# Weight unfolding moved from GpSimd to the Vector engine, early V evictions on ScalarE, and the last chunk's output projection split into an early and a final part

A Trainium2 kernel in raw Bass for eight cores, reviewed for correctness before it was run.

## The reference

~~~python
import numpy as np
import jax
import jax.numpy as jnp
def _softmax(x, axis=-1):
    return jax.nn.softmax(x, axis=axis)
def _gelu(x):
    return jax.nn.gelu(x, approximate=True)
def _silu(x):
    return jax.nn.silu(x)
def _sigmoid(x):
    return jax.nn.sigmoid(x)
def _layernorm(x, axis=-1, eps=1e-5):
    m = jnp.mean(x, axis=axis, keepdims=True)
    v = jnp.var(x, axis=axis, keepdims=True)
    return (x - m) / jnp.sqrt(v + eps)
def _scatter_add(tgt, idx, src, axis=0):
    return tgt.at[idx].add(src)
def _segment_sum(src, seg, n):
    return jax.ops.segment_sum(src, seg, n)
kernel_name = 'mk_prb_d1_jaxref_1024_7d342d'
def setup_inputs(seed: int = 0):
    np.random.seed(seed)
    _w = jnp.asarray
    def _L0_attn_setup():
        import jax, jax.numpy as jnp
        import numpy as np
        _PAIRS = [(0, 1), (0, 2), (0, 3), (1, 2), (1, 3), (2, 3)]
        _J6 = jnp.array([[0, 0, 0, 0, 0, 1], [0, 0, 0, 0, -1, 0], [0, 0, 0, 1, 0, 0], [0, 0, 1, 0, 0, 0], [0, -1, 0, 0, 0, 0], [1, 0, 0, 0, 0, 0]], dtype=jnp.float32)
        _SCALE = 6.0 ** (-0.5)
        def exterior(p1, p2):
            parts = [p1[..., i] * p2[..., j] - p1[..., j] * p2[..., i] for i, j in _PAIRS]
            L = jnp.stack(parts, axis=-1)
            n = jnp.maximum(jnp.linalg.norm(L, axis=-1, keepdims=True), 1e-12)
            return L / n
        key = jax.random.key(seed)
        ks = jax.random.split(key, 9)
        B, T, D, H = (2, 2048, 1024, 16)
        s = D ** (-0.5)
        return {'x': jax.random.normal(ks[0], (B, T, D), dtype=jnp.float32), 'W1_q': jax.random.normal(ks[1], (4 * H, D), dtype=jnp.float32) * s, 'W2_q': jax.random.normal(ks[2], (4 * H, D), dtype=jnp.float32) * s, 'W1_k': jax.random.normal(ks[3], (4 * H, D), dtype=jnp.float32) * s, 'W2_k': jax.random.normal(ks[4], (4 * H, D), dtype=jnp.float32) * s, 'W_v': jax.random.normal(ks[5], (D, D), dtype=jnp.float32) * s, 'b_v': jnp.zeros((D,), dtype=jnp.float32), 'W_out': jax.random.normal(ks[6], (D, D), dtype=jnp.float32) * s, 'b_out': jnp.zeros((D,), dtype=jnp.float32)}
    _L0_attn_in = _L0_attn_setup()
    def _L0_ffn_setup():
        import jax, jax.numpy as jnp
        import numpy as np
        OUT_FEATURES = 512
        IN_FEATURES = 512
        def _unfold_tt(G1, G2):
            W = jnp.einsum('abcd,cefg->abefdg', G1, G2)
            return W.reshape(OUT_FEATURES, IN_FEATURES)
        key = jax.random.key(seed)
        ks = jax.random.split(key, 5)
        std = np.sqrt(2.0 / IN_FEATURES).astype(np.float32)
        x = jax.random.normal(ks[0], (8, 4096, 2 * IN_FEATURES), dtype=jnp.float32)
        G1_R = jax.random.uniform(ks[1], (1, 32, 4, 32), jnp.float32, -std, std)
        G2_R = jax.random.uniform(ks[2], (4, 16, 1, 16), jnp.float32, -std, std)
        G1_I = jax.random.uniform(ks[3], (1, 32, 4, 32), jnp.float32, -std, std)
        G2_I = jax.random.uniform(ks[4], (4, 16, 1, 16), jnp.float32, -std, std)
        bias_real = jnp.zeros((OUT_FEATURES,), jnp.float32)
        bias_imag = jnp.zeros((OUT_FEATURES,), jnp.float32)
        return {'x': x, 'G1_R': G1_R, 'G2_R': G2_R, 'G1_I': G1_I, 'G2_I': G2_I, 'bias_real': bias_real, 'bias_imag': bias_imag}
    _L0_ffn_in = _L0_ffn_setup()
    _d = {
        "L0_attn_x": _L0_attn_in["x"],
        "L0_attn_W1_q": _L0_attn_in["W1_q"],
        "L0_attn_W2_q": _L0_attn_in["W2_q"],
        "L0_attn_W1_k": _L0_attn_in["W1_k"],
        "L0_attn_W2_k": _L0_attn_in["W2_k"],
        "L0_attn_W_v": _L0_attn_in["W_v"],
        "L0_attn_b_v": _L0_attn_in["b_v"],
        "L0_attn_W_out": _L0_attn_in["W_out"],
        "L0_attn_b_out": _L0_attn_in["b_out"],
        "L0_ffn_G1_R": _L0_ffn_in["G1_R"],
        "L0_ffn_G2_R": _L0_ffn_in["G2_R"],
        "L0_ffn_G1_I": _L0_ffn_in["G1_I"],
        "L0_ffn_G2_I": _L0_ffn_in["G2_I"],
        "L0_ffn_bias_real": _L0_ffn_in["bias_real"],
        "L0_ffn_bias_imag": _L0_ffn_in["bias_imag"],
    }
    _x0 = _d["L0_attn_x"]
    _d["L0_attn_x"] = jax.random.normal(jax.random.fold_in(jax.random.key(seed), 1), (32, 2048, 1024), dtype=_x0.dtype)
    del _x0
    return _d
def reference(L0_attn_x, L0_attn_W1_q, L0_attn_W2_q, L0_attn_W1_k, L0_attn_W2_k, L0_attn_W_v, L0_attn_b_v, L0_attn_W_out, L0_attn_b_out, L0_ffn_G1_R, L0_ffn_G2_R, L0_ffn_G1_I, L0_ffn_G2_I, L0_ffn_bias_real, L0_ffn_bias_imag):
    def _L0_attn_ref(x, W1_q, W2_q, W1_k, W2_k, W_v, b_v, W_out, b_out):
        import jax, jax.numpy as jnp
        import numpy as np
        _PAIRS = [(0, 1), (0, 2), (0, 3), (1, 2), (1, 3), (2, 3)]
        _J6 = jnp.array([[0, 0, 0, 0, 0, 1], [0, 0, 0, 0, -1, 0], [0, 0, 0, 1, 0, 0], [0, 0, 1, 0, 0, 0], [0, -1, 0, 0, 0, 0], [1, 0, 0, 0, 0, 0]], dtype=jnp.float32)
        _SCALE = 6.0 ** (-0.5)
        def exterior(p1, p2):
            parts = [p1[..., i] * p2[..., j] - p1[..., j] * p2[..., i] for i, j in _PAIRS]
            L = jnp.stack(parts, axis=-1)
            n = jnp.maximum(jnp.linalg.norm(L, axis=-1, keepdims=True), 1e-12)
            return L / n
        B, T, D = x.shape
        H = W1_q.shape[0] // 4
        d_head = D // H
        q1 = (x @ W1_q.T).reshape(B, T, H, 4)
        q2 = (x @ W2_q.T).reshape(B, T, H, 4)
        L_q = exterior(q1, q2)
        k1 = (x @ W1_k.T).reshape(B, T, H, 4)
        k2 = (x @ W2_k.T).reshape(B, T, H, 4)
        L_k = exterior(k1, k2)
        JL_k = L_k @ _J6.T
        scores = jnp.einsum('bqhc,bkhc->bhqk', L_q, JL_k) * _SCALE
        causal = jnp.tril(jnp.ones((T, T), dtype=bool))
        scores = jnp.where(causal, scores, -jnp.inf)
        attn = jax.nn.softmax(scores, axis=-1)
        v = (x @ W_v.T + b_v).reshape(B, T, H, d_head)
        out = jnp.einsum('bhqk,bkhd->bqhd', attn, v).reshape(B, T, D)
        return out @ W_out.T + b_out
    def _L0_ffn_ref(x, G1_R, G2_R, G1_I, G2_I, bias_real, bias_imag):
        import jax, jax.numpy as jnp
        import numpy as np
        OUT_FEATURES = 512
        IN_FEATURES = 512
        def _unfold_tt(G1, G2):
            W = jnp.einsum('abcd,cefg->abefdg', G1, G2)
            return W.reshape(OUT_FEATURES, IN_FEATURES)
        W_real = _unfold_tt(G1_R, G2_R)
        W_imag = _unfold_tt(G1_I, G2_I)
        x_real, x_imag = jnp.split(x, 2, axis=-1)
        out_real = x_real @ W_real.T - x_imag @ W_imag.T + bias_real
        out_imag = x_real @ W_imag.T + x_imag @ W_real.T + bias_imag
        return jnp.concatenate([out_real, out_imag], axis=-1)
    x = L0_attn_x
    xn = _layernorm(x, axis=-1)
    x = x + _L0_attn_ref(xn, L0_attn_W1_q, L0_attn_W2_q, L0_attn_W1_k, L0_attn_W2_k, L0_attn_W_v, L0_attn_b_v, L0_attn_W_out, L0_attn_b_out) + _L0_ffn_ref(xn, L0_ffn_G1_R, L0_ffn_G2_R, L0_ffn_G1_I, L0_ffn_G2_I, L0_ffn_bias_real, L0_ffn_bias_imag)
    return x
~~~

## The kernel before

This version passed the check below.

~~~python
import numpy as np
from collections import deque
from contextlib import ExitStack
import concourse.bass as bass
import concourse.mybir as mybir
from concourse.bass import AP
from concourse.bass_utils import run_bass_kernel_spmd
F32 = mybir.dt.float32
BF16 = mybir.dt.bfloat16
AF = mybir.ActivationFunctionType
OP = mybir.AluOpType
AX = mybir.AxisListType
NB = 4
T = 2048
D = 1024
H = 16
CH = 4
NCH = 4
RING = 20
SCALE = 6.0 ** (-0.5)
LN2 = 0.6931471805599453
COMP = [3, 2, 0, 1]
class Sem:
    def __init__(self, stack, nc, name):
        self.h = stack.enter_context(nc.semaphore(name))
        self.n = 0
        self.had = {}
    def inc(self, instr, k=1):
        instr.then_inc(self.h, k)
        self.n += k
        return self.n
    def wait(self, eng, n):
        if n > self.had.get(id(eng), 0):
            eng.wait_ge(self.h, n)
            self.had[id(eng)] = n
def view(t, off, dims, p0=0, np_=128):
    a = t[:]
    row = a.ap[0][0]
    return AP(a.tensor, a.offset + p0 * row + off, [[row, np_]] + [list(d) for d in dims])
def dview(a, off, dims):
    return AP(a.tensor, a.offset + off, [list(d) for d in dims])
def build(nb=NB):
    nc = bass.Bass("TRN2", target_bir_lowering=False, dynamic_dma_scratch_size=4096)
    def din(name, shape):
        return nc.dram_tensor(name, list(shape), F32, kind="ExternalInput").ap()
    x_d = din("x", [nb * T, D])
    wqk_d = din("wqkT", [D, 256])
    wv_d = din("wvT", [D, D])
    wo_d = din("woP", [D, D])
    bv_d = din("bvP", [128, 8])
    bout_d = din("bout", [D])
    bri_d = din("bri", [D])
    g1_d = din("g1x", [2, 32, 128])
    g2_d = din("g2x", [2, 16, 64])
    tri_d = din("c_tri", [128, 256])
    y_d = nc.dram_tensor("y", [nb * T, D], F32, kind="ExternalOutput").ap()
    st = ExitStack()
    def sb(name, cols, dtype):
        return st.enter_context(nc.sbuf_tensor(name, [128, cols], dtype))
    with st:
        wqk = sb("wqk", 8 * 256, BF16)
        wv = sb("wv", 8 * 1024, BF16)
        wo = sb("wo", 8 * 1024, BF16)
        wr = sb("wr", 4 * 512, BF16)
        wi = sb("wi", 4 * 512, BF16)
        wn = sb("wn", 4 * 512, BF16)
        xnT = [sb(f"xnT{i}", CH * 1024, BF16) for i in range(4)]
        vt = sb("vt", RING * 1024, BF16)
        fk = sb("fk", RING * 512, BF16)
        fq = [sb(f"fq{i}", 4 * 512, BF16) for i in range(2)]
        oT = [sb(f"oT{i}", 8 * 512, BF16) for i in range(2)]
        ex = [sb(f"ex{i}", 4 * 512, BF16) for i in range(3)]
        xst = [sb(f"xst{i}", D, F32) for i in range(3)]
        xb = [sb(f"xb{i}", D, F32) for i in range(2)]
        xnb = [sb(f"xnb{i}", D, BF16) for i in range(2)]
        fpad = sb("fpad", 2 * 1024, BF16)
        qks = sb("qks", 8 * 96, F32)
        ua = sb("ua", 4 * 96, F32)
        ub = sb("ub", 4 * 96, F32)
        n2 = sb("n2", 64, F32)
        rn = sb("rn", 64, F32)
        stat = [sb(f"stat{i}", 16, F32) for i in range(2)]
        rden = sb("rden", 512, F32)
        outb = sb("outb", D, F32)
        tri = sb("tri", 256, BF16)
        ones = sb("ones", 32, BF16)
        cvec = sb("cvec", 2, F32)
        bvs = sb("bvs", 8, F32)
        bvh = sb("bvh", 16, BF16)
        def ps(name, cols):
            return st.enter_context(nc.psum_tensor(name, [128, cols], F32))
        S = ps("S", 2048)
        OA = ps("OA", 512)
        OB = ps("OB", 512)
        DN = ps("DN", 512)
        F = ps("F", 512)
        def sem(name):
            return Sem(st, nc, "sem_" + name)
        tS, vS, sS, gS = sem("t"), sem("v"), sem("s"), sem("g")
        d_wqk, d_wo, d_c = sem("wqk"), sem("wo"), sem("c")
        d_wv = [sem(f"wv{i}") for i in range(2)]
        d_tri, d_g2, d_b = sem("tri"), sem("g2"), sem("b")
        d_x = [sem(f"x{i}") for i in range(3)]
        d_x0 = [sem(f"first{i}") for i in range(2 * CH)]
        d_xt = [sem(f"xt{i}") for i in range(2)]
        d_f = sem("f")
        d_xb = [sem(f"xb{i}") for i in range(2)]
        d_y = [sem(f"y{i}") for i in range(2)]
        TE, VE, SE, GE, SY = nc.tensor, nc.vector, nc.scalar, nc.gpsimd, nc.sync
        NT = nb * T // 128
        NC = NT // CH
        f_free = [None]
        x_in = {}
        x_used = {}
        xt_in = {}
        xnb_free = [None, None]
        xt_used = {}
        f_in = {}
        fpad_free = [None]
        v_in = {}
        o_in = {}
        o_used = {}
        q_used = [0, 0]
        kv_used = {}
        s_free = [0, 0]
        ex_free = [None, None, None]
        acc_free = [0, 0]
        xb_in = [0, 0]
        outb_in = [0]
        ffn_in = [0]
        def wait_for(eng, token):
            if token is not None:
                token[0].wait(eng, token[1])
        ident = tri[:, 128:256]
        d_tri.inc(GE.dma_start(tri[:], tri_d), 16)
        d_wqk.inc(GE.dma_start(view(wqk, 0, [[256, 8], [1, 256]]),
                               dview(wqk_d, 0, [[256, 128], [128 * 256, 8], [1, 256]])), 16)
        for half in range(2):
            for q in range(2):
                d_wv[half].inc(GE.dma_start(view(wv, q * 4096 + half * 512, [[1024, 4], [1, 512]]),
                                            dview(wv_d, q * 512 * 1024 + half * 512,
                                                  [[1024, 128], [128 * 1024, 4], [1, 512]])), 16)
        for q in range(4):
            d_wo.inc(GE.dma_start(view(wo, q * 2048, [[1024, 2], [1, 1024]]),
                                  dview(wo_d, q * 256 * 1024, [[1024, 128], [128 * 1024, 2], [1, 1024]])), 16)
        early = [xst[0][:], xst[1][:], xst[2][:], ex[0][:].bitcast(F32), ex[1][:].bitcast(F32),
                 ex[2][:].bitcast(F32), oT[0][:, 0:2048].bitcast(F32), oT[0][:, 2048:4096].bitcast(F32)]
        for t in range(2 * CH):
            x_in[t] = (d_x0[t], d_x0[t].inc(SY.dma_start(early[t], x_d[t * 128:(t + 1) * 128, :]), 16))
        fb = vt[:].bitcast(F32)
        G1O, G2O, TERM = 8 * 512, 8 * 512 + 1024, 8 * 512 + 1536
        def fview(off, dims):
            return dview(fb, off, [list(fb.ap[0])] + dims)
        for ri in range(2):
            for j in range(4):
                d_g2.inc(SY.dma_start(fview(G1O + (ri * 4 + j) * 128, [[1, 128]]),
                                      dview(g1_d[ri], j * 8 * 128, [[128, 8], [0, 16], [1, 128]])), 16)
            d_g2.inc(SY.dma_start(fview(G2O + ri * 64, [[1, 64]]),
                                  dview(g2_d[ri], 0, [[0, 8], [64, 16], [1, 64]])), 16)
        d_c.inc(SY.dma_start(bvs[:], bv_d), 16)
        vS.inc(VE.memset(cvec[:, 0:1], 1e-5))
        vS.inc(VE.memset(cvec[:, 1:2], 20 * LN2))
        vS.inc(VE.memset(ones[:], 1.0))
        vS.inc(VE.memset(fpad[:], 0.0))
        consts = vS.n
        def x_tile(t):
            return early[t] if t < 2 * CH else xst[t % 3][:]
        def load_x(t):
            s = t % 3
            vS.wait(SY, x_used[t - 3 if t >= 2 * CH + 3 else s])
            x_in[t] = (d_x[s], d_x[s].inc(SY.dma_start(xst[s][:], x_d[t * 128:(t + 1) * 128, :]), 16))
        def ln_stats(t):
            x, q = x_tile(t), stat[t % 2]
            wait_for(VE, x_in[t])
            vS.inc(VE.bn_stats(q[:, 0:6], x[:, 0:512]))
            vS.inc(VE.bn_stats(q[:, 6:12], x[:, 512:1024]))
            vS.wait(VE, vS.n)
            return vS.inc(VE.bn_aggr(q[:, 12:14], q[:, 0:12]))
        def ln_rstd(t, stats):
            q = stat[t % 2]
            vS.wait(SE, max(stats, consts))
            sS.inc(SE.activation(q[:, 14:15], q[:, 13:14], AF.Ln, bias=cvec[:, 0:1]))
            sS.wait(SE, sS.n)
            return sS.inc(SE.activation(q[:, 15:16], q[:, 14:15], AF.Exp, scale=-0.5))
        def ln_apply(t, rstd, on_pe=False):
            q, u = stat[t % 2], t % 2
            c = t // CH
            sS.wait(VE, rstd)
            wait_for(VE, xnb_free[u])
            x_used[t] = vS.inc(VE.tensor_scalar(xnb[u][:], x_tile(t), q[:, 12:13], q[:, 15:16],
                                                OP.subtract, OP.mult))
            if on_pe:
                transpose_x(t)
                return
            vS.wait(SY, x_used[t])
            if c >= 4:
                tS.wait(SY, xt_used[c - 4])
            dst = view(xnT[c % 4], (t % CH) * 1024, [[128, 8], [1, 128]])
            xt_in[t] = xnb_free[u] = (d_xt[u], d_xt[u].inc(SY.dma_start_transpose(dst, xnb[u][:]), 16))
        def transpose_pe(p, blocks):
            sS.wait(TE, s_free[p])
            d_tri.wait(TE, 16)
            for k, blk in enumerate(blocks):
                ins = TE.matmul(S[:, p * 1024 + k * 128:p * 1024 + (k + 1) * 128], blk, ident,
                                start=True, stop=True)
            return tS.inc(ins)
        def transpose_x(t):
            p, u = t % 2, t % 2
            vS.wait(TE, x_used[t])
            mm = transpose_pe(p, [xnb[u][:, k * 128:(k + 1) * 128] for k in range(8)])
            xnb_free[u] = (tS, mm)
            tS.wait(SE, mm)
            o = (t % CH) * 1024
            s_free[p] = sS.inc(SE.activation(xnT[t // CH][:, o:o + 1024], S[:, p * 1024:(p + 1) * 1024],
                                             AF.Copy))
            xt_in[t] = (sS, sS.n)
        def transpose_features(t0):
            for j in range(2):
                t, p = t0 + j, j
                mm = transpose_pe(p, [fpad[:, j * 1024 + k * 128:j * 1024 + (k + 1) * 128] for k in range(8)])
                tS.wait(SE, mm)
                sS.inc(SE.activation(view(fq[0], t * 128, [[512, 4], [1, 128]]),
                                     view(S, p * 1024, [[128, 4], [1, 128]]), AF.Copy))
                s_free[p] = sS.inc(SE.activation(fk[:, t * 512:t * 512 + 512],
                                                 S[:, p * 1024 + 512:(p + 1) * 1024], AF.Copy))
            fpad_free[0] = (tS, mm)
            f_in[t0 // 2] = (sS, sS.n)
        def xnT_of(t, kc):
            o = (t % CH) * 1024 + kc * 128
            return xnT[(t // CH) % 4][:, o:o + 128]
        def by_columns(lo, hi, stationary, moving, start, stop, bank=F):
            for j in range(4):
                ins = TE.matmul(bank[32 * j:32 * j + 32, lo:hi], stationary[:, 32 * j:32 * j + 32], moving,
                                start=start, stop=stop, tile_position=(0, 32 * j))
            return ins
        def evicted(token):
            f_free[0] = token
            background()
        def qk_products(c, p, bank=F):
            t0 = c * CH + 2 * p
            d_wqk.wait(TE, 16)
            for j in range(2):
                wait_for(TE, xt_in[t0 + j])
                for kc in range(8):
                    ins = by_columns(j * 256, (j + 1) * 256, xnT_of(t0 + j, kc),
                                     wqk[:, kc * 256:(kc + 1) * 256], kc == 0, kc == 7, bank)
                    if (j, kc) == (1, 7):
                        tS.inc(ins)
                    yield 0.5
        def qk_copy(mm, bank=F):
            tS.wait(VE, mm)
            vS.inc(VE.tensor_copy(view(qks, 0, [[96, 8], [1, 64]]), view(bank, 0, [[64, 8], [1, 64]])))
            return (vS, vS.inc(VE.tensor_copy(view(qks, 64, [[96, 8], [1, 32]]),
                                              view(bank, 16, [[64, 8], [1, 32]]))))
        def qk_unit(c, p):
            wait_for(TE, f_free[0])
            yield from qk_products(c, p)
            mm = tS.n
            while ext:
                ext.popleft()()
            token = qk_copy(mm)
            ext.extend(exterior_pieces(c * CH + 2 * p))
            evicted(token)
        def exterior_pieces(t0, on_pe=False):
            def plane(v, slot, n):
                return view(qks, v * 96 + slot * 16, [[192, 4], [1, n * 16]])
            def plane3(v, slot):
                return view(qks, v * 96 + slot * 16, [[192, 4], [16, 3], [1, 16]])
            def one3(v):
                return view(qks, v * 96, [[192, 4], [0, 3], [1, 16]])
            def first(t, half):
                return view(t, half * 48, [[96, 4], [1, 48]])
            def first3(t, half):
                return view(t, half * 48, [[96, 4], [16, 3], [1, 16]])
            def products():
                vS.wait(VE, f_tok)
                vS.inc(VE.tensor_tensor(first(ua, 0), plane(0, 2, 3), plane(1, 3, 3), OP.mult))
                vS.inc(VE.tensor_tensor(first(ub, 0), plane(0, 3, 3), plane(1, 2, 3), OP.mult))
                vS.inc(VE.tensor_tensor(first3(ua, 1), plane3(0, 1), one3(1), OP.mult))
                vS.inc(VE.tensor_tensor(first3(ub, 1), one3(0), plane3(1, 1), OP.mult))
            def squares():
                vS.wait(VE, vS.n)
                vS.inc(VE.tensor_tensor(ua[:], ua[:], ub[:], OP.subtract))
                vS.wait(VE, vS.n)
                vS.inc(VE.tensor_tensor(ub[:], ua[:], ua[:], OP.mult))
            got = []
            def norms():
                vS.wait(VE, vS.n)
                vS.inc(VE.tensor_reduce(view(n2, 0, [[16, 4], [1, 16]]),
                                        view(ub, 0, [[96, 4], [1, 16], [16, 6]]), AX.X, OP.add))
                vS.wait(VE, vS.n)
                vS.inc(VE.tensor_scalar(n2[:], n2[:], 1e-24, None, OP.max))
                got.append(vS.n)
            def rsqrt():
                vS.wait(SE, max(got[0], consts))
                sS.inc(SE.activation(rn[:], n2[:], AF.Ln, scale=2.0 ** 40))
                sS.wait(SE, sS.n)
                got.append(sS.inc(SE.activation(rn[:], rn[:], AF.Exp, scale=-0.5, bias=cvec[:, 1:2])))
            def scale():
                sS.wait(VE, got[1])
                wait_for(VE, fpad_free[0])
                def heads(off, n):
                    return (view(fpad, off, [[1024, 2], [32, 16], [1, n]]))
                def comps(off, n):
                    return view(ua, off, [[192, 2], [1, 16], [16, n]])
                def rnb(side, n):
                    return view(rn, side * 16, [[32, 2], [1, 16], [0, n]])
                vS.inc(VE.tensor_tensor(heads(0, 6), comps(0, 6), rnb(0, 6), OP.mult))
                vS.inc(VE.tensor_tensor(heads(512, 3), comps(96 + 48, 3), rnb(1, 3), OP.mult))
                vS.inc(VE.tensor_tensor(heads(515, 3), comps(96, 3), rnb(1, 3), OP.mult))
                c = t0 // CH
                if on_pe:
                    vS.wait(TE, vS.n)
                    transpose_features(t0)
                    return
                vS.wait(SY, vS.n)
                tS.wait(SY, q_used[c % 2])
                b = t0 // 16
                if b >= 1:
                    tS.wait(SY, kv_used[b - 1] if t0 % 16 >= CH else kv_used.get(b - 2, 0))
                for j in range(2):
                    t = t0 + j
                    d_f.inc(SY.dma_start_transpose(
                        view(fq[c % 2], (t % CH) * 128, [[512, 4], [1, 128]]),
                        fpad[:, j * 1024:j * 1024 + 512]), 16)
                    d_f.inc(SY.dma_start_transpose(
                        view(fk, (t % RING) * 512, [[128, 4], [1, 128]]),
                        fpad[:, j * 1024 + 512:j * 1024 + 1024]), 16)
                f_in[t0 // 2] = fpad_free[0] = (d_f, d_f.n)
            f_tok = vS.n
            def on_dve(piece):
                def run():
                    piece()
                    return True
                return run
            return [on_dve(products), on_dve(squares), on_dve(norms), rsqrt, on_dve(scale)]
        def v_unit(t, half, by_act=False):
            wait_for(TE, xt_in[t])
            d_wv[half].wait(TE, 32)
            wait_for(TE, f_free[0])
            for kc in range(8):
                ins = by_columns(0, 512, xnT_of(t, kc),
                                 wv[:, kc * 1024 + half * 512:kc * 1024 + half * 512 + 512],
                                 start=(kc == 0), stop=(kc == 7))
                if kc == 7:
                    tS.inc(ins)
                yield 1.0
            o = (t % RING) * 1024 + half * 512
            if by_act:
                tS.wait(SE, tS.n)
                f_free[0] = v_in[t, half] = (sS, sS.inc(SE.activation(vt[:, o:o + 512], F[:], AF.Copy)))
                return
            tS.wait(VE, tS.n)
            b = t // 16
            if b >= 1:
                tS.wait(VE, kv_used[b - 1] if t % 16 >= CH else kv_used.get(b - 2, 0))
            if t == 2 * CH:
                gS.wait(VE, ffn_in[0])
            v_in[t, half] = (vS, vS.inc(VE.tensor_copy(vt[:, o:o + 512], F[:])))
            evicted(v_in[t, half])
        def load_xb(t):
            s = t % 2
            d_y[s].wait(SY, 16 * (t // 2))
            if t < 2:
                vS.wait(SY, outb_in[0])
            d_xb[s].inc(SY.dma_start(xb[s][:], x_d[t * 128:(t + 1) * 128, :]), 16)
            d_xb[s].wait(GE, d_xb[s].n)
            vS.wait(GE, outb_in[0])
            for h in range(2):
                gS.inc(GE.tensor_tensor(xb[s][:, h * 512:(h + 1) * 512], xb[s][:, h * 512:(h + 1) * 512],
                                        outb[:, h * 512:(h + 1) * 512], OP.add))
            xb_in[s] = gS.n
        def out_unit(t, half):
            c, s = t // CH, t % 2
            gS.wait(TE, ffn_in[0])
            wait_for(TE, f_free[0])
            for kc in range(8):
                w = (wr, wi)[half] if kc < 4 else (wn, wr)[half]
                by_columns(0, 512, xnT_of(t, kc), w[:, (kc % 4) * 512:(kc % 4) * 512 + 512],
                           start=(kc == 0), stop=False)
                yield 1.0
            d_wo.wait(TE, 64)
            for gs in range(8):
                vS.wait(TE, o_in[c, gs // 2])
                o = gs * 512 + (t % CH) * 128
                ins = by_columns(0, 512, oT[c % 2][:, o:o + 128],
                                 wo[:, gs * 1024 + half * 512:gs * 1024 + half * 512 + 512],
                                 start=False, stop=(gs == 7))
                if gs == 7:
                    tS.inc(ins)
                yield 1.0
            tS.wait(VE, tS.n)
            xt_used[c] = o_used[c] = tS.n
            gS.wait(VE, xb_in[s])
            cols = slice(half * 512, half * 512 + 512)
            n = vS.inc(VE.tensor_tensor(xb[s][:, cols], F[:], xb[s][:, cols], OP.add))
            if half == 1:
                vS.wait(SY, vS.n)
                d_y[s].inc(SY.dma_start(y_d[t * 128:(t + 1) * 128, :], xb[s][:]), 16)
                if t + 2 < NT:
                    later.append(lambda: load_xb(t + 2))
            evicted((vS, n))
        def ffn_weights():
            d_g2.wait(GE, d_g2.n)
            for ri in range(2):
                for j in range(4):
                    for c in range(4):
                        a = fview(G1O + (ri * 4 + j) * 128 + c * 32, [[1, 32], [0, 16]])
                        b = fview(G2O + ri * 64 + c * 16, [[0, 32], [1, 16]])
                        if c > 0:
                            gS.inc(GE.tensor_tensor(fview(TERM + 512, [[16, 32], [1, 16]]), a, b, OP.mult))
                            gS.wait(GE, gS.n)
                            dst = fview(TERM, [[1, 512]]) if c < 3 else (wr, wi)[ri][:, j * 512:(j + 1) * 512]
                            gS.inc(GE.tensor_tensor(dst, fview(TERM, [[1, 512]]), fview(TERM + 512, [[1, 512]]),
                                                    OP.add))
                        else:
                            gS.inc(GE.tensor_tensor(fview(TERM, [[16, 32], [1, 16]]), a, b, OP.mult))
                        gS.wait(GE, gS.n)
            ffn_in[0] = gS.inc(GE.tensor_scalar(wn[:], wi[:], -1.0, None, OP.mult))
        def bias_unit():
            d_c.wait(VE, 16)
            vS.inc(VE.tensor_copy(bvh[:, 0:8], bvs[:]))
            vS.wait(VE, vS.n)
            vS.inc(VE.tensor_tensor(bvh[:, 8:16], bvs[:], bvh[:, 0:8], OP.subtract))
            vS.wait(VE, vS.n)
            vS.inc(VE.tensor_copy(view(vt, 18 * 1024, [[128, 16], [1, 128]]), view(bvh, 0, [[1, 16], [0, 128]])))
            tok = vS.n
            for s, src in enumerate((bout_d, bri_d)):
                d_b.inc(SY.dma_start(xb[s][:], dview(src, 0, [[0, 128], [1, 1024]])), 16)
            d_wo.wait(TE, 64)
            vS.wait(TE, tok)
            for half in range(2):
                wait_for(TE, f_free[0])
                for k in range(16):
                    ins = TE.matmul(F[:], vt[:, 18 * 1024 + k * 128:18 * 1024 + k * 128 + 128],
                                    wo[:, (k % 8) * 1024 + half * 512:(k % 8) * 1024 + half * 512 + 512],
                                    start=(k == 0), stop=(k == 15))
                    if k == 15:
                        tS.inc(ins)
                    yield 1.0
                cols = slice(half * 512, half * 512 + 512)
                d_b.wait(VE, 32)
                vS.inc(VE.tensor_tensor(outb[:, cols], xb[0][:, cols], xb[1][:, cols], OP.add))
                tS.wait(VE, tS.n)
                vS.wait(VE, vS.n)
                evicted((vS, vS.inc(VE.tensor_tensor(outb[:, cols], F[:], outb[:, cols], OP.add))))
            outb_in[0] = vS.n
            load_xb(0)
            load_xb(1)
        def shape(c, kt):
            return max(kt - 4 * (c % NCH), 0) * 128
        def in_pairs(c, kt):
            return c % NCH >= 2 and shape(c, kt) < 256
        def scores(c, g, kt, m0, heads):
            b, w = c // NCH, c % NCH
            t = 16 * b + kt
            off = shape(c, kt)
            pairs = range(m0 // 2, (m0 + heads) // 2)
            sS.wait(TE, max(s_free[p] for p in pairs))
            wait_for(TE, f_in[max(t // 2, (16 * b + 4 * w + 3) // 2)])
            for m in range(m0, m0 + heads):
                o = (t % RING) * 512 + g * 128
                ins = TE.matmul(S[:, m * 512 + off:(m + 1) * 512],
                                fk[32 * m:32 * m + 6, o:o + 128],
                                fq[c % 2][32 * m:32 * m + 6, g * 512 + off:(g + 1) * 512],
                                start=True, stop=True, tile_position=(32 * m, 0))
            q_used[c % 2] = tS.inc(ins)
        def exps(i, c, kt, mm, m0, heads):
            off = shape(c, kt)
            tS.wait(SE, mm)
            wait_for(SE, ex_free[i % 3])
            dims = [[512, heads], [1, 512 - off]]
            n = sS.inc(SE.activation(view(ex[i % 3], m0 * 512 + off, dims), view(S, m0 * 512 + off, dims),
                                     AF.Exp, scale=SCALE))
            for p in range(m0 // 2, (m0 + heads) // 2):
                s_free[p] = n
        def mask(i, c, g, kt, tok):
            sS.wait(VE, tok[1])
            d_tri.wait(VE, 16)
            blk = view(ex[i % 3], shape(c, kt), [[512, 4], [1, 128]])
            return (vS, vS.inc(VE.tensor_tensor(blk, blk, view(tri, 0, [[0, 4], [1, 128]]), OP.mult)))
        def sums(i, c, g, kt, tok):
            b, w = c // NCH, c % NCH
            t = 16 * b + kt
            last = 4 * w + 3
            off = shape(c, kt)
            wait_for(TE, tok)
            wait_for(TE, v_in[t, g // 2])
            if kt == 0:
                vS.wait(TE, acc_free[0])
                sS.wait(TE, acc_free[1])
            e = ex[i % 3]
            for part, acc in enumerate((OA, OB, DN)):
                for m in range(4):
                    o = (t % RING) * 1024 + (4 * g + m) * 64 + part * 32
                    ins = TE.matmul(acc[32 * m:32 * m + 32, off:512],
                                    ones[:, 0:32] if part == 2 else vt[:, o:o + 32],
                                    e[:, m * 512 + off:(m + 1) * 512],
                                    start=(kt == 0), stop=(kt == last), tile_position=(0, 32 * m))
            ex_free[i % 3] = (tS, tS.inc(ins))
            if kt == last and g == 3 and w == NCH - 1:
                kv_used[b] = tS.n
        def reciprocals():
            tS.wait(SE, tS.n)
            vS.wait(SE, acc_free[0])
            acc_free[1] = sS.inc(SE.activation(rden[:], DN[:], AF.Ln))
            sS.wait(SE, sS.n)
            return sS.inc(SE.activation(rden[:], rden[:], AF.Exp, scale=-1.0))
        def normalize(c, g, mm, r):
            tS.wait(VE, mm)
            sS.wait(VE, r)
            tS.wait(VE, o_used.get(c - 2, 0))
            for part, acc in enumerate((OA, OB)):
                o = (2 * g + part) * 512
                vS.inc(VE.tensor_tensor(oT[c % 2][:, o:o + 512], acc[:], rden[:], OP.mult))
            acc_free[0] = o_in[c, g] = vS.n
        ext = deque()
        lns = deque()
        later = deque()
        pieces_at_once = [1]
        def background():
            for _ in range(pieces_at_once[0]):
                for lane in [lane for lane in (ext, lns) if lane]:
                    if lane.popleft()():
                        break
        def ln_pipeline(tiles, on_pe=False):
            stats, rstd = {}, {}
            tiles = list(tiles)
            def first(t):
                def piece():
                    stats[t] = ln_stats(t)
                    return True
                return piece
            def second(t, follower):
                def piece():
                    rstd[t] = ln_rstd(t, stats[t])
                    if follower is not None:
                        stats[follower] = ln_stats(follower)
                    return follower is not None
                return piece
            def third(t):
                def piece():
                    ln_apply(t, rstd[t], on_pe)
                    if 2 * CH <= t < NT - 3:
                        load_x(t + 3)
                    return True
                return piece
            out = [first(tiles[0])]
            for t, follower in zip(tiles, tiles[1:] + [None]):
                out += [second(t, follower), third(t)]
            return out
        vS.wait(TE, consts)
        for piece in ln_pipeline(range(CH), True):
            piece()
        qk_mm = []
        for p, bank in enumerate((F, OA)):
            for _ in qk_products(0, p, bank):
                pass
            qk_mm.append(tS.n)
        f_free[0] = qk_copy(qk_mm[0], F)
        for piece in exterior_pieces(0, True):
            piece()
        acc_free[0] = qk_copy(qk_mm[1], OA)[1]
        features = exterior_pieces(2, True)
        for piece in features[:-1]:
            piece()
        for t in range(CH):
            for _ in v_unit(t, 0, True):
                pass
        features[-1]()
        vS.wait(GE, vS.n)
        ffn_weights()
        for t in range(CH):
            for _ in v_unit(t, 1, True):
                pass
        for piece in ln_pipeline(range(CH, 2 * CH), True):
            piece()
        for t in range(2 * CH, 2 * CH + 3):
            load_x(t)
        for k in range(3):
            ex_free[k] = (vS, x_used[3 + k])
        class Unit:
            def __init__(self, gen, cost):
                self.gen, self.left = gen, cost
            def run(self, n):
                while n > 0 and self.left > 0:
                    done = next(self.gen)
                    self.left -= done
                    n -= done
                if self.left <= 0:
                    for _ in self.gen:
                        raise AssertionError("cost")
        class Fillers:
            def __init__(self, c):
                nxt, prev = c + 1, c - 1
                self.qk, self.vs, self.outs = deque(), deque(), deque()
                if nxt < NC:
                    self.qk.extend(Unit(qk_unit(nxt, p), 8.0) for p in range(2))
                    self.vs.extend(Unit(v_unit(nxt * CH + t, h), 8.0) for t in range(CH) for h in range(2))
                if c == 0:
                    self.vs.append(Unit(bias_unit(), 32.0))
                else:
                    self.outs.extend(Unit(out_unit(prev * CH + t, h), 16.0)
                                     for t in range(CH) for h in range(2))
                self.now = None
                self.done = 0.0
                self.started = 0
                self.ends = 4
                self.cost = sum(u.left for q in (self.qk, self.vs, self.outs) for u in q)
            def choose(self, end):
                n = self.started
                self.started += 1
                if self.qk and not end and n != 1 and (n == 0 or n >= 5):
                    return self.qk.popleft()
                spare = len(self.outs) - self.ends
                if self.outs and (end or not self.vs or 16 * spare > 8 * len(self.vs)):
                    return self.outs.popleft()
                for q in (self.vs, self.qk, self.outs):
                    if q:
                        return q.popleft()
                return None
            def work(self, target, end=False, slack=3.0):
                while self.done < target - 0.4:
                    if self.now is None:
                        self.now = self.choose(end)
                        if self.now is None:
                            return
                    u = self.now
                    n = target - self.done
                    n = u.left if u.left <= n + slack else n
                    left = u.left
                    u.run(n)
                    self.done += left - u.left
                    if u.left > 0:
                        return
                    self.now = None
                    if target - self.done < 8.0 and not end:
                        return
            def rest(self):
                self.work(1e9, True)
        def quotas(c, steps, cost):
            def of(kt):
                return (512 - shape(c, kt)) / 512
            act = [of(kt) * 1.72 + (0.34 if in_pairs(c, kt) else 0.87) + (1.2 if kt == 1 else 0.0)
                   for _, kt in steps]
            pe = [5 * of(kt) + 2.0 if in_pairs(c, kt) else 4 * of(kt) + 1.0 for _, kt in steps]
            least = [12.0 if kt == 1 else 0.0 for _, kt in steps]
            low, high = 0.0, 100.0
            for _ in range(60):
                r = (low + high) / 2
                q = [max(x, r * a - p) for a, p, x in zip(act, pe, least)]
                low, high = (r, high) if sum(q) < cost else (low, r)
            return q
        def last_of_group(p):
            return p[3] == 4 * (p[1] % NCH) + 3
        pend = deque()
        i = 0
        for c in range(NC):
            w = c % NCH
            fill = Fillers(c)
            pieces_at_once[0] = 2 if c == 0 else 1
            if c + 2 < NC:
                lns.extend(ln_pipeline(range((c + 2) * CH, (c + 3) * CH)))
            steps = [(g, kt) for g in range(4) for kt in range(4 * w + 4)]
            quota = quotas(c, steps, fill.cost)
            target = 0.0
            for k, (g, kt) in enumerate(steps):
                pairs = in_pairs(c, kt)
                due = pend.popleft() if len(pend) == 2 else None
                end = due is not None and last_of_group(due)
                scores(c, g, kt, 0, 2 if pairs else 4)
                mm = tS.n
                exps(i, c, kt, mm, 0, 2 if pairs or end else 4)
                if due is not None:
                    sums(*due)
                if end:
                    ended, r = tS.n, reciprocals()
                if pairs:
                    scores(c, g, kt, 2, 2)
                    mm = tS.n
                if pairs or end:
                    exps(i, c, kt, mm, 2, 2)
                if pend and pend[-1][3] >= 4 * (pend[-1][1] % NCH):
                    p = pend.pop()
                    pend.append(p[:4] + (mask(*p),))
                pend.append((i, c, g, kt, (sS, sS.n)))
                target += quota[k]
                if end:
                    normalize(due[1], due[2], ended, r)
                    fill.ends -= 1
                    fill.work(max(target, fill.done + 12.0), True)
                else:
                    fill.work(target, False, 8.0 if kt == 0 else 3.0)
                if later and (k % 2 == 1 or w == 0):
                    later.popleft()()
                i += 1
            fill.rest()
            for lane in (ext, lns):
                while lane:
                    lane.popleft()()
            while later:
                later.popleft()()
        p = pend.pop()
        pend.append(p[:4] + (mask(*p),))
        while pend:
            p = pend.popleft()
            sums(*p)
            if last_of_group(p):
                normalize(p[1], p[2], tS.n, reciprocals())
        for t in range(CH):
            for half in range(2):
                for _ in out_unit((NC - 1) * CH + t, half):
                    pass
            while later:
                later.popleft()()
        for s in range(2):
            d_y[s].wait(SY, d_y[s].n)
    return nc
def kernel(L0_attn_x, L0_attn_W1_q, L0_attn_W2_q, L0_attn_W1_k, L0_attn_W2_k,
           L0_attn_W_v, L0_attn_b_v, L0_attn_W_out, L0_attn_b_out,
           L0_ffn_G1_R, L0_ffn_G2_R, L0_ffn_G1_I, L0_ffn_G2_I,
           L0_ffn_bias_real, L0_ffn_bias_imag):
    def f32(a):
        return np.asarray(a, dtype=np.float32)
    x = np.ascontiguousarray(f32(L0_attn_x))
    sides = [(f32(L0_attn_W1_q), f32(L0_attn_W2_q)), (f32(L0_attn_W1_k), f32(L0_attn_W2_k))]
    cols = [m.reshape(H, 4, D)[:, i, :] for side in sides for m in side for i in COMP]
    wqkT = np.ascontiguousarray(np.concatenate(cols, axis=0).T)
    wvT = np.ascontiguousarray(f32(L0_attn_W_v).T)
    feat = np.array([(4 * g + m) * 64 + s * 32 + d
                     for g in range(4) for s in range(2) for m in range(4) for d in range(32)])
    woP = np.ascontiguousarray(f32(L0_attn_W_out).T[feat])
    bvP = np.ascontiguousarray(f32(L0_attn_b_v)[feat].reshape(8, 128).T)
    bout = np.ascontiguousarray(f32(L0_attn_b_out))
    bri = np.concatenate([f32(L0_ffn_bias_real), f32(L0_ffn_bias_imag)])
    g1x = np.stack([np.ascontiguousarray(f32(a)[0].transpose(2, 1, 0).reshape(32, 128))
                    for a in (L0_ffn_G1_R, L0_ffn_G1_I)])
    g2x = np.stack([np.ascontiguousarray(f32(a)[:, :, 0, :].transpose(2, 0, 1).reshape(16, 64))
                    for a in (L0_ffn_G2_R, L0_ffn_G2_I)])
    c_tri = np.concatenate([(np.arange(128)[None, :] >= np.arange(128)[:, None]).astype(np.float32),
                            np.eye(128, dtype=np.float32)], axis=1)
    shared = dict(wqkT=wqkT, wvT=wvT, woP=woP, bvP=bvP, bout=bout, bri=bri, g1x=g1x, g2x=g2x, c_tri=c_tri)
    nc = build(NB)
    in_maps = []
    for core in range(8):
        m = dict(shared)
        m["x"] = np.ascontiguousarray(x[core * NB:(core + 1) * NB].reshape(NB * T, D))
        in_maps.append(m)
    res = run_bass_kernel_spmd(nc, in_maps, core_ids=list(range(8)))
    return np.concatenate([np.asarray(r["y"], dtype=np.float32).reshape(NB, T, D) for r in res.results], axis=0)
~~~

## The change

The FFN weight unfolding leaves the slow GpSimd chain and becomes small Vector pieces, run in the background of the prologue and of chunk 0, while ScalarE evicts the V products there. For the last chunk, the FFN part and the first finished attention groups of each output tile are computed as filler work and added into the residual buffers. Only the remaining groups are left after the attention loop, and they rotate over five PSUM banks with half-tile stores. The idle `xst` buffers hold three of the last four residual tiles, so all four can be preloaded.

~~~diff
--- before.py
+++ after.py
@@ -124,9 +124,9 @@
         kv_used = {}
         s_free = [0, 0]
         ex_free = [None, None, None]
         acc_free = [0, 0]
-        xb_in = [0, 0]
+        xb_in = {}
         outb_in = [0]
         ffn_in = [0]
         def wait_for(eng, token):
             if token is not None:
@@ -347,77 +347,104 @@
                 yield 1.0
             o = (t % RING) * 1024 + half * 512
             if by_act:
                 tS.wait(SE, tS.n)
-                f_free[0] = v_in[t, half] = (sS, sS.inc(SE.activation(vt[:, o:o + 512], F[:], AF.Copy)))
+                v_in[t, half] = (sS, sS.inc(SE.activation(vt[:, o:o + 512], F[:], AF.Copy)))
+                evicted(v_in[t, half])
                 return
             tS.wait(VE, tS.n)
             b = t // 16
             if b >= 1:
                 tS.wait(VE, kv_used[b - 1] if t % 16 >= CH else kv_used.get(b - 2, 0))
-            if t == 2 * CH:
-                gS.wait(VE, ffn_in[0])
             v_in[t, half] = (vS, vS.inc(VE.tensor_copy(vt[:, o:o + 512], F[:])))
             evicted(v_in[t, half])
+        def residual(t):
+            return xst[t - (NT - CH)] if NT - CH <= t < NT - 1 else xb[t % 2]
         def load_xb(t):
-            s = t % 2
-            d_y[s].wait(SY, 16 * (t // 2))
-            if t < 2:
-                vS.wait(SY, outb_in[0])
-            d_xb[s].inc(SY.dma_start(xb[s][:], x_d[t * 128:(t + 1) * 128, :]), 16)
-            d_xb[s].wait(GE, d_xb[s].n)
+            r = residual(t)
+            vS.wait(SY, outb_in[0])
+            if r is xb[t % 2]:
+                d_y[t % 2].wait(SY, y_out.get(t - (4 if t == NT - 1 else 2), 0))
+                d = d_xb[t % 2]
+            else:
+                vS.wait(SY, max(x_used[NT - 3 + k] for k in range(3)))
+                d = d_x[(t - (NT - CH)) % 3]
+            n = d.inc(SY.dma_start(r[:], x_d[t * 128:(t + 1) * 128, :]), 16)
+            d.wait(GE, n)
             vS.wait(GE, outb_in[0])
             for h in range(2):
-                gS.inc(GE.tensor_tensor(xb[s][:, h * 512:(h + 1) * 512], xb[s][:, h * 512:(h + 1) * 512],
+                gS.inc(GE.tensor_tensor(r[:, h * 512:(h + 1) * 512], r[:, h * 512:(h + 1) * 512],
                                         outb[:, h * 512:(h + 1) * 512], OP.add))
-            xb_in[s] = gS.n
+            xb_in[t] = gS.n
+        y_out = {}
+        def out_products(t, half, bank, groups, ffn):
+            c = t // CH
+            vS.wait(TE, ffn_in[0])
+            if ffn:
+                for kc in range(8):
+                    w = (wr, wi)[half] if kc < 4 else (wn, wr)[half]
+                    ins = by_columns(0, 512, xnT_of(t, kc), w[:, (kc % 4) * 512:(kc % 4) * 512 + 512],
+                                     kc == 0, False, bank)
+                    yield 1.0
+            d_wo.wait(TE, 64)
+            for g in groups:
+                vS.wait(TE, o_in[c, g])
+                for gs in (2 * g, 2 * g + 1):
+                    o = gs * 512 + (t % CH) * 128
+                    ins = by_columns(0, 512, oT[c % 2][:, o:o + 128],
+                                     wo[:, gs * 1024 + half * 512:gs * 1024 + half * 512 + 512],
+                                     not ffn and gs == 2 * groups[0], gs == 2 * groups[-1] + 1, bank)
+                    if gs == 2 * groups[-1] + 1:
+                        xt_used[c] = o_used[c] = tS.inc(ins)
+                    yield 1.0
+        def out_add(t, half, bank):
+            tS.wait(VE, tS.n)
+            gS.wait(VE, xb_in[t])
+            r = residual(t)[:, half * 512:half * 512 + 512]
+            return vS.inc(VE.tensor_tensor(r, bank, r, OP.add))
+        def store(t, half):
+            cols = slice(0, 1024) if half is None else slice(half * 512, half * 512 + 512)
+            vS.wait(SY, vS.n)
+            y_out[t] = d_y[t % 2].inc(SY.dma_start(y_d[t * 128:(t + 1) * 128, cols], residual(t)[:, cols]), 16)
         def out_unit(t, half):
-            c, s = t // CH, t % 2
-            gS.wait(TE, ffn_in[0])
             wait_for(TE, f_free[0])
-            for kc in range(8):
-                w = (wr, wi)[half] if kc < 4 else (wn, wr)[half]
-                by_columns(0, 512, xnT_of(t, kc), w[:, (kc % 4) * 512:(kc % 4) * 512 + 512],
-                           start=(kc == 0), stop=False)
-                yield 1.0
-            d_wo.wait(TE, 64)
-            for gs in range(8):
-                vS.wait(TE, o_in[c, gs // 2])
-                o = gs * 512 + (t % CH) * 128
-                ins = by_columns(0, 512, oT[c % 2][:, o:o + 128],
-                                 wo[:, gs * 1024 + half * 512:gs * 1024 + half * 512 + 512],
-                                 start=False, stop=(gs == 7))
-                if gs == 7:
-                    tS.inc(ins)
-                yield 1.0
-            tS.wait(VE, tS.n)
-            xt_used[c] = o_used[c] = tS.n
-            gS.wait(VE, xb_in[s])
-            cols = slice(half * 512, half * 512 + 512)
-            n = vS.inc(VE.tensor_tensor(xb[s][:, cols], F[:], xb[s][:, cols], OP.add))
+            yield from out_products(t, half, F, range(4), True)
+            n = out_add(t, half, F[:])
             if half == 1:
-                vS.wait(SY, vS.n)
-                d_y[s].inc(SY.dma_start(y_d[t * 128:(t + 1) * 128, :], xb[s][:]), 16)
-                if t + 2 < NT:
-                    later.append(lambda: load_xb(t + 2))
+                store(t, None)
+                if t + 2 < NT - CH or t + 4 == NT - 1:
+                    later.append(lambda: load_xb(t + (2 if t + 2 < NT - CH else 4)))
             evicted((vS, n))
-        def ffn_weights():
-            d_g2.wait(GE, d_g2.n)
-            for ri in range(2):
-                for j in range(4):
-                    for c in range(4):
-                        a = fview(G1O + (ri * 4 + j) * 128 + c * 32, [[1, 32], [0, 16]])
-                        b = fview(G2O + ri * 64 + c * 16, [[0, 32], [1, 16]])
-                        if c > 0:
-                            gS.inc(GE.tensor_tensor(fview(TERM + 512, [[16, 32], [1, 16]]), a, b, OP.mult))
-                            gS.wait(GE, gS.n)
-                            dst = fview(TERM, [[1, 512]]) if c < 3 else (wr, wi)[ri][:, j * 512:(j + 1) * 512]
-                            gS.inc(GE.tensor_tensor(dst, fview(TERM, [[1, 512]]), fview(TERM + 512, [[1, 512]]),
-                                                    OP.add))
-                        else:
-                            gS.inc(GE.tensor_tensor(fview(TERM, [[16, 32], [1, 16]]), a, b, OP.mult))
-                        gS.wait(GE, gS.n)
-            ffn_in[0] = gS.inc(GE.tensor_scalar(wn[:], wi[:], -1.0, None, OP.mult))
+        def early_groups(t):
+            return range(2 if t < NT - 2 else 3)
+        def early_unit(t, half):
+            wait_for(TE, f_free[0])
+            yield from out_products(t, half, F, early_groups(t), True)
+            n = out_add(t, half, F[:])
+            evicted((vS, n))
+        def ffn_pieces(ri, j):
+            w = (wr, wi)[ri][:, j * 512:(j + 1) * 512]
+            def products():
+                d_g2.wait(VE, d_g2.n)
+                vS.inc(VE.tensor_tensor(fview(TERM, [[512, 4], [16, 32], [1, 16]]),
+                                        fview(G1O + (ri * 4 + j) * 128, [[32, 4], [1, 32], [0, 16]]),
+                                        fview(G2O + ri * 64, [[16, 4], [0, 32], [1, 16]]), OP.mult))
+                return True
+            def pairs():
+                vS.wait(VE, vS.n)
+                vS.inc(VE.tensor_tensor(fview(TERM + 2048, [[1, 1024]]), fview(TERM, [[1, 1024]]),
+                                        fview(TERM + 1024, [[1, 1024]]), OP.add))
+                return True
+            def total():
+                vS.wait(VE, vS.n)
+                vS.inc(VE.tensor_tensor(w, fview(TERM + 2048, [[1, 512]]), fview(TERM + 2560, [[1, 512]]),
+                                        OP.add))
+                if ri == 1:
+                    vS.wait(VE, vS.n)
+                    vS.inc(VE.tensor_scalar(wn[:, j * 512:(j + 1) * 512], w, -1.0, None, OP.mult))
+                ffn_in[0] = vS.n
+                return True
+            return [products, pairs, total]
         def bias_unit():
             d_c.wait(VE, 16)
             vS.inc(VE.tensor_copy(bvh[:, 0:8], bvs[:]))
             vS.wait(VE, vS.n)
@@ -515,13 +542,14 @@
                 vS.inc(VE.tensor_tensor(oT[c % 2][:, o:o + 512], acc[:], rden[:], OP.mult))
             acc_free[0] = o_in[c, g] = vS.n
         ext = deque()
         lns = deque()
+        ffn = deque()
         later = deque()
         pieces_at_once = [1]
         def background():
             for _ in range(pieces_at_once[0]):
-                for lane in [lane for lane in (ext, lns) if lane]:
+                for lane in [lane for lane in (ext, lns, ffn) if lane]:
                     if lane.popleft()():
                         break
         def ln_pipeline(tiles, on_pe=False):
             stats, rstd = {}, {}
@@ -567,22 +595,26 @@
         for t in range(CH):
             for _ in v_unit(t, 0, True):
                 pass
         features[-1]()
-        vS.wait(GE, vS.n)
-        ffn_weights()
+        pieces_at_once[0] = 2
+        lns.extend(ln_pipeline(range(CH, 2 * CH), True))
+        for ri in range(2):
+            for j in range(4):
+                ffn.extend(ffn_pieces(ri, j))
+        background()
         for t in range(CH):
             for _ in v_unit(t, 1, True):
                 pass
-        for piece in ln_pipeline(range(CH, 2 * CH), True):
-            piece()
+        while lns:
+            background()
         for t in range(2 * CH, 2 * CH + 3):
             load_x(t)
         for k in range(3):
             ex_free[k] = (vS, x_used[3 + k])
         class Unit:
-            def __init__(self, gen, cost):
-                self.gen, self.left = gen, cost
+            def __init__(self, gen, cost, ready=lambda: True):
+                self.gen, self.left, self.ready = gen, cost, ready
             def run(self, n):
                 while n > 0 and self.left > 0:
                     done = next(self.gen)
                     self.left -= done
@@ -595,14 +627,19 @@
                 nxt, prev = c + 1, c - 1
                 self.qk, self.vs, self.outs = deque(), deque(), deque()
                 if nxt < NC:
                     self.qk.extend(Unit(qk_unit(nxt, p), 8.0) for p in range(2))
-                    self.vs.extend(Unit(v_unit(nxt * CH + t, h), 8.0) for t in range(CH) for h in range(2))
+                    self.vs.extend(Unit(v_unit(nxt * CH + t, h, c == 0), 8.0) for t in range(CH) for h in range(2))
                 if c == 0:
                     self.vs.append(Unit(bias_unit(), 32.0))
                 else:
                     self.outs.extend(Unit(out_unit(prev * CH + t, h), 16.0)
                                      for t in range(CH) for h in range(2))
+                if nxt == NC:
+                    for t in range(NT - CH, NT):
+                        n = len(early_groups(t))
+                        self.outs.extend(Unit(early_unit(t, h), 8.0 + 2 * n, lambda n=n: (c, n - 1) in o_in)
+                                         for h in range(2))
                 self.now = None
                 self.done = 0.0
                 self.started = 0
                 self.ends = 4
@@ -612,8 +649,10 @@
                 self.started += 1
                 if self.qk and not end and n != 1 and (n == 0 or n >= 5):
                     return self.qk.popleft()
                 spare = len(self.outs) - self.ends
+                if self.outs and not self.outs[0].ready():
+                    return None
                 if self.outs and (end or not self.vs or 16 * spare > 8 * len(self.vs)):
                     return self.outs.popleft()
                 for q in (self.vs, self.qk, self.outs):
                     if q:
@@ -657,9 +696,11 @@
         i = 0
         for c in range(NC):
             w = c % NCH
             fill = Fillers(c)
-            pieces_at_once[0] = 2 if c == 0 else 1
+            pieces_at_once[0] = 3 if c == 0 else 1
+            if c == NC - 1:
+                later.extend(lambda t=t: load_xb(t) for t in range(NT - CH, NT - 1))
             if c + 2 < NC:
                 lns.extend(ln_pipeline(range((c + 2) * CH, (c + 3) * CH)))
             steps = [(g, kt) for g in range(4) for kt in range(4 * w + 4)]
             quota = quotas(c, steps, fill.cost)
@@ -694,9 +735,9 @@
                 if later and (k % 2 == 1 or w == 0):
                     later.popleft()()
                 i += 1
             fill.rest()
-            for lane in (ext, lns):
+            for lane in (ext, lns, ffn):
                 while lane:
                     lane.popleft()()
             while later:
                 later.popleft()()
@@ -706,14 +747,16 @@
             p = pend.popleft()
             sums(*p)
             if last_of_group(p):
                 normalize(p[1], p[2], tS.n, reciprocals())
-        for t in range(CH):
-            for half in range(2):
-                for _ in out_unit((NC - 1) * CH + t, half):
-                    pass
-            while later:
-                later.popleft()()
+        banks = [F[:]] + [S[:, k * 512:(k + 1) * 512] for k in range(4)]
+        bank_free = [f_free[0]] + 4 * [(sS, max(s_free))]
+        for k, (t, half) in enumerate((t, h) for t in range(NT - CH, NT) for h in range(2)):
+            wait_for(TE, bank_free[k % 5])
+            for _ in out_products(t, half, banks[k % 5], range(len(early_groups(t)), 4), False):
+                pass
+            bank_free[k % 5] = (vS, out_add(t, half, banks[k % 5]))
+            store(t, half)
         for s in range(2):
             d_y[s].wait(SY, d_y[s].n)
     return nc
 def kernel(L0_attn_x, L0_attn_W1_q, L0_attn_W2_q, L0_attn_W1_k, L0_attn_W2_k,
~~~

## The check

The check is the build for the chip, then a run in the instruction-level simulator with its race detector on. The run must end, and the outputs must be finite and agree with the reference within bounds. The ways it can end:

A. it passes
B. a data race: two accesses to the same memory (SBUF, PSUM or DRAM) that nothing orders, a PSUM bank conflict among them
C. a semaphore race: a wait that different increments can meet, or an increment or clear that is not ordered with a wait and can change what the wait sees
D. deadlock or hang: instructions wait on each other for ever, whether the build finds the cycle, the simulator stops, or the run times out
E. NaN or inf turns up in an output or on the way
F. wrong values: finite, but they differ from the reference by more than the check allows
G. a read of memory that was never written or still holds another tile's data, or an access out of bounds
H. the build refuses the kernel: no space, an operand or instruction that the hardware rules do not allow, or a check of the builder such as low-precision accumulation
I. the chip stops the program with an error

## The review, before the run

NT = 64 and NC = 16. Code is emitted in one sequential pass, and every `Sem.wait` takes a count already incremented, so a circular wait cannot form.

**FFN scratch in `vt`.**
- `TERM` is float 5632. The pieces reach `TERM+3072` = 8704, the start of tile 17. G1 and G2 sit in tiles 8–10, and `bias_unit` uses tiles 18–19, so nothing overlaps.
- The old `gS.wait(VE, ffn_in[0])` before the tile 8 write is gone. The scratch is now read only by VE, and chunk 0 ends by draining `(ext, lns, ffn)`. Tile 8 is written in chunk 1.
- `pairs` and `total` each begin with `vS.wait(VE, vS.n)`, so the next `products` overwrites `TERM` only after `pairs` has completed. The last `total` read is also covered by a wait, before the `wn` write.
- `d_g2.wait(VE, d_g2.n)` waits for all ten loads.
- TE waits `vS` on `ffn_in[0]` from chunk 1 on, when the value is final and includes `wn`.
- The operands use three free dimensions with zero steps, as `first3` and `one3` already do. The sum (c0+c2)+(c1+c3) is in fp32.

**Prologue.** `lns` has nine pieces. One `background()` call and four evictions give ten slots, and `while lns` closes any gap. `x_used[3..7]` therefore exist before `ex_free` is set. `transpose_x` still waits on `s_free[p]`. The ScalarE V copies hand F over through an `sS` token in `f_free`. Chunk 0 writes only tiles 4–7.

**Residual loads.**
- Tiles 60, 61 and 62 go to `xst[0..2]`, after SY waits `max(x_used[61..63])`. VE consumed `x_in[61..63]` before that, so reuse of `d_x` is ordered too.
- Tile 63 goes to `xb[1]` after `y_out[59]`. Tile 61 is in `xst[1]`, so 59 really is the last earlier user.
- `xb_in` is now a dict, so a load emitted too late would be a KeyError. In chunk 15 the loads of 60–62 pop at k = 1, 3, 5. The loads of 58 and 59 have two out units (32 cost) of room, at about 3.6 per step and about 12 at a group end. Tile 63's load is queued after `(59,1)`, near k = 33, while its early unit is gated until k = 49. Chunks 1–14 keep their old filler schedule.

**Early units.** Yields are 8 + 2n, matching the declared cost. Normalization of groups 0, 1 and 2 is emitted at k = 17, 33 and 49, so the `ready` keys exist, and `rest()` finds every unit ready. Chunk 15 has no `vs` or `qk`, so returning None starves nothing.

**Tail (least trusted).**
- VE adds a second time into a residual that VE already updated, with no direct VE wait on `vS`. TE waits `f_free[0]`, the `vS` token of the last early add, and later `o_in[15,3]`. VE then waits the resulting `tS`. That chain orders all eight halves.
- S banks wait `(sS, max(s_free))`, which covers every exp read. F and S0–S1 are reused at k = 5–7 behind `bank_free` tokens from their VE reads.
- `start` fires at `gs == 2 * groups[0]` in each column quadrant. `range(2,4)` and `range(3,4)` complement the early groups exactly.
- Several stores share one `d_y` semaphore, but the only later wait is for its full total. The stores cover disjoint columns.

**Python.** The generator of `lambda t=t:` parses as intended, and `lambda n=n` binds correctly. Slicing an AP again by partition in `by_columns` extends the AP slicing already used for `stationary`.

**Numerics.** One more fp32 addition per output does not matter.

Chances: A 0.86, B 0.05, C 0.02, D 0.01, E 0.01, F 0.02, G 0.01, H 0.02, I 0.00.

Forecast: A

## The result

The version passed the check. It also gave the right result on a Trainium2 chip.

## Why

The version passed the simulator with its race detector on and was right on the chip. No run with a part removed is shown, so what follows is the ordering read from the code. Each "would have" is not run.

**FFN scratch inside `vt`.** `fview` uses floats, 512 per ring tile. G1 and G2 start at tile 8, `TERM` is 5632, and the last scratch float is before 8704, the start of tile 17. `bias_unit` uses tiles 18 and 19, and chunk 0 fills V tiles 4 to 7, so these regions are disjoint. Every read of the scratch is on VE. `pairs` and `total` both open with `vS.wait(VE, vS.n)`, which covers the reads and writes of the piece before. The old `gS.wait(VE, ffn_in[0])` could go because `for lane in (ext, lns, ffn):` empties the lane before chunk 1 writes tile 8. Had `ffn` been missing from that tuple, pieces left over could have met tile 8 writes, and `vS.wait(TE, ffn_in[0])` could have waited for too small a count.

**ScalarE eviction of V.** With `by_act`, `v_unit` returns before the `kv_used` wait. That is safe here: the flag is set in the prologue and for `c == 0`, whose tiles 0 to 7 belong to batch 0 and have no earlier occupant that attention reads. The token `(sS, ...)` goes both to `v_in` and, through `evicted`, to `f_free`. On a later batch's chunk a recorded `kv_used` count cannot exceed the `tS.n` that ScalarE has just waited for, so the early return would skip the lookup that raises a KeyError when the count is missing, not an order of its own.

**Residual buffers of the last chunk.** `xst[0]` last held tile 63, `xst[1]` tile 61 and `xst[2]` tile 62. SY waits `max(x_used[NT - 3 + k] for k in range(3))`, which covers all three. SY has in fact already waited for each of these counts in `ln_apply`, before it issued that tile's transpose, so here the wait states the rule and adds no new order. Tile 63 uses `xb[1]`, and its load waits `y_out` of tile 59, the last store from there, because tile 61 is in `xst[1]`.

**Two adds into one residual.** The tail's `out_add` has no VE wait on `vS`. The order runs through TE. The first tail unit waits `f_free[0]`, the `vS` token of the last early add. TE later waits `o_in[c, 3]`, whose count is higher still, and VE then waits `tS`. The early units are emitted before the last group is normalized, so every early add lies under those counts.

**PSUM banks in the tail.** The S banks wait `(sS, max(s_free))`, which covers the last exps. On reuse, each bank waits the `vS` token of the add that read it. `not ffn and gs == 2 * groups[0]` sets `start` on the first matmul of a tail group. If the test had been `gs == 0`, no tail matmul would have had `start`. By the Trainium skill (PSUM — Partial Sum Buffer), such a matmul adds onto old contents where the written bit is set.

**Nothing counted twice or lost.** Tiles 60 and 61 take groups 0–1 early and 2–3 late; tiles 62 and 63 take 0–2 early and 3 late. `ready` tests `(c, n - 1) in o_in`, and groups 0 to 2 are normalized before `fill.rest()`. A unit that also needed group 3 would not have been ready there; `choose` would have returned `None` and `work` would have dropped the rest silently.

**Not settled.** The pass shows that no `xb_in[t]` lookup came too early, since that would be a KeyError, but not how many steps were to spare. It also does not show which waits are strictly needed, and no timing is given.

## On a chip

A hazard of the silicon that bears on the two residual adds is the stale same-engine read: the Trainium skill (VectorE: DVE Perf Modes) reports that without a semaphore a Vector instruction can read an earlier one's output stale. Here the second residual add is ordered behind the first through `vS` and `tS` by the code, and the chip run gave the right result. That run does not bound behaviour under other conditions.

## The review in hindsight

The forecast was right. The step that decided it was the one marked least trusted: VE adds twice into a residual with no direct wait, and the review followed the order through `f_free[0]`, `o_in[15,3]` and the resulting `tS`. Tracing the last users of `xst` and the complement of the early and late groups closed two other places where wrong values could have come in.

One argument was thinner than the rest. The claim that the `xb_in` lookups come late enough rested on an average, "about 3.6 per step", and on "near k = 33". The quota differs by step, `work` has slack, and `later` is not popped inside `fill.rest()`. Walking `quotas` and `work` step by step for chunk 15 would have proved it; the pass only confirms the outcome.

## What to carry to other kernels

When work moves from one engine to another, list every wait that named the old engine and find what replaces each: a wait on the new engine's own semaphore, a drained queue, or a new token. Program order on the Vector engine alone does not make a read after a write safe. When an accumulation is split into an early and a late part, check that the two index ranges are exact complements, that the late part sets `start` on its own first matmul, and that the second add is ordered behind the first, if need be through another engine's semaphore. When an idle buffer gets a new use, find its true last occupant by the ring index.
